# A change to a kernel

A Trainium2 kernel in raw Bass. Each change is traced through the code before it is run; then its result is given, and at the end why.

## The inputs

From the reference program:

~~~python
kernel_name = 'mk_sandwich_d2_jaxref_r8_2c8213'
~~~

The reference program's inputs, by name, type and shape:

~~~text
L0_attn_x: float32 [1, 1024, 256]
L0_attn_w_qkv: float32 [6144, 256]
L0_attn_w_out: float32 [256, 2048]
L0_ffn_W_up: float32 [1024, 256]
L0_ffn_W_gate: float32 [1024, 256]
L0_ffn_W_down: float32 [256, 1024]
L1_attn_Wdq: float32 [64, 256]
L1_attn_Wuq: float32 [256, 64]
L1_attn_Wdkv: float32 [64, 256]
L1_attn_Wuk: float32 [256, 64]
L1_attn_Wuv: float32 [256, 64]
L1_attn_Wo: float32 [256, 256]
L1_ffn_lut: float32 [16]
L1_ffn_gate_idx: int32 [688, 256]
L1_ffn_up_idx: int32 [688, 256]
L1_ffn_down_idx: int32 [256, 688]
~~~

## The kernel

This version passes the check below. Parts that the changes do not touch are left out, as marked.

~~~python
from contextlib import ExitStack
import concourse.bass as bass
from concourse import mybir
F32 = mybir.dt.float32
F32R = mybir.dt.float32r
I32 = mybir.dt.int32
BF16 = mybir.dt.bfloat16
F16 = mybir.dt.float16
ALU = mybir.AluOpType
ACT = mybir.ActivationFunctionType
AX = mybir.AxisListType
P = 128
NT = 8
D = 256
# ... lines 15 to 21 left out
SCALE0 = 128.0 ** -0.5
NEG = -(2.0 ** 100)
E_UP = 2.0 ** 15
X_UP = 2.0 ** 11
# ... lines 26 to 28 left out
WB = 6
NA = 7
class Signal:
    def __init__(self, sem, ended, by, step=1):
        self.sem, self.ended, self.by, self.step, self.n, self.at = sem, ended, by, step, 0, {}
    def mark(self, *key):
        self.n += self.step
        self.at[key] = self.n
        if self.step == 1:
            self.ended[self.by] = (self.sem, self.n)
        return self.sem, self.n
# ... lines 40 to 43 left out
class Waits:
    def __init__(self, engine):
        self.engine, self.passed = engine, {}
    def wait_ge(self, sem, value):
        if self.passed.get(sem.name, 0) < value:
            self.passed[sem.name] = value
            self.engine.wait_ge(sem, value)
# ... lines 51 to 54 left out
def f32(ap):
    return ap.bitcast(F32)
# ... lines 57 to 64 left out
def merge(a, b):
    sa, sb = sum(c for c, f in a), sum(c for c, f in b)
    todo, done_a, done_b = [], 0.0, 0.0
    a, b = list(a), list(b)
    while a or b:
        if a and (not b or done_a * sb <= done_b * sa):
            done_a += a[0][0]
            todo.append(a.pop(0))
        else:
            done_b += b[0][0]
            todo.append(b.pop(0))
# ... lines 76 to 79 left out
def order_of_heads():
# ... lines 81 to 85 left out
        others += [("ternary", m, c) for c in range(4)]
        for step, n in zip(others, (4, 1, 1, 1, 2, 2, 1, 1, 1, 2)):
            prep += [step] + width[:n]
            del width[:n]
    prep += width
# ... lines 91 to 97 stand in the diff
              ("v", 0, 0), ("v", 0, 1)]
    todo = []
    for step in before:
        what, j = step[0], int(step[1])
        if what == "t":
            todo.append(("stats", 0, 1, 4 * j, 4))
        elif what == "n":
# ... lines 105 to 114 stand in the diff
        elif what == "v":
            todo.append((("square_wv", "norm_wv", "scale_wv", "turn_norm", "split_wv")[j], 0))
        elif what in "Xxy":
            todo.append(project(*firsts[j])["Xxy".index(what)])
        else:
            todo.append(({"S": "scores", "M": "max", "e": "exp", "i": "row_inv", "h": "cast_e", "l": "rest_e"}[what], 0, j))
    todo += [("load_wv", 2), ("split_wo", 0), ("load_wo", 1), ("square_wv", 2)]
    loads = []
    order = ("i3 f0 F0 h3 A7 M0 l3 S0 p0 e0 X0 x0 i0 h0 M1 e1 S1 x1 O0 y0 l0 S2 X1 o0 i1 p1 w1 y1 w0 h1 S3 M2 "
             "p4 A0 A1 X2 A2 A3 l1 p2 e2 x2 i2 A4 M3 A5 A6 h2 y2 l2 w2 p3 e3").split()
    last_but_one = [s for step in order for s in {"O0": ("O0", "O1"), "o0": ("o0", "o1")}.get(step, (step,))]
    last = ("i3 h3 L0 w3 l3 A7 L1 L2 f0 L6 L3 F0 w4 A0 L4 A1 L5 A2 A3 A4 L7 A5 A6 w5").split()
    end = ("A7 U0 f0 F0 o0 O0 O1 U1 o1").split()
    orders = {NU - 2: last_but_one, NU - 1: last, NU: end}
    slots = ["p0", "p1", "p2", "p3", "p4"]
    out0 = [("norm_out", 1, t) for t in range(4)]
    in0 = [("norm_in", 1, t) for t in range(4)]
    beside = {"L0": [("stats", 1, 0, 0, 4)], "L1": out0[0:2], "L2": out0[2:4], "L3": [("stats", 1, 1, 0, 4)],
# ... lines 133 to 140 stand in the diff
    for u in range(NU + 1):
        g, r = u // 4, u % 4
        h2 = 2 * g
        proj = ([("qk", h2, 0, 1), ("v", h2, 2), ("v", h2, 3)],
                [("qk", h2 + 1, 0, 1), ("v", h2 + 2, 0), ("v", h2 + 2, 1)],
                [("qk", h2 + 2, 1, 0), ("qk", h2 + 2, 0, 0), ("qk", h2 + 2, 1, 1)],
                [("qk", h2 + 3, 1, 0), ("qk", h2 + 3, 0, 0), ("qk", h2 + 3, 1, 1)])[r]
        proj = [at for at in proj if at[1] < H0 and u < NU]
        for step in orders.get(u, order):
            what, j = step[0], int(step[1])
            if what in "SMe":
                todo.append(({"S": "scores", "M": "max", "e": "exp"}[what], u + 1, j))
            elif what in "ihl":
                todo.append(({"i": "row_inv", "h": "cast_e", "l": "rest_e"}[what], u if j == 3 else u + 1, j))
            elif what == "A" and j < NA:
                todo.append(("attend", u, j))
            elif what == "A" and u > 0:
                todo.append(("attend", u - 1, j))
            elif what in "fF" and u > 0:
                todo.append(({"f": "finish_hi", "F": "finish_lo"}[what], u - 1))
            elif what in "Oo" and r < 2 and g > 0:
                todo.append(({"O": "out_proj", "o": "out_add"}[what], g - 1, 1, j if u == NU else r))
            elif what in "Oo" and r >= 2:
                todo.append(({"O": "out_proj", "o": "out_add"}[what], g, 0, 1 if j else r - 2))
            elif what in "Xxy" and j < len(proj):
                todo.append(project(*proj[j])["Xxy".index(what)])
# ... lines 167 to 175 stand in the diff
                left = len(slots) * (NU - 1 - u) - slots.index(step)
                n = -(-len(prep) // max(1, left))
                todo += prep[:n]
                del prep[:n]
            todo += beside.get(step, [])
    return todo + [("reuse", "heads")]
def hidden_steps(f, steps):
    todo, unsplit, early = [], [], {(0, 0, 0), (0, 1, 0), (1, 0, 0), (1, 1, 0)}
    second = False
    for step in steps:
        if step[0] == "hidden":
            e, half = step[1:]
            if (f, e, half) not in early:
                todo.append(("up_gate", f, e, half))
            todo.append(("hidden", f, e, half))
            unsplit.append((e, half))
            if half == 0 or second:
                while len(unsplit) > 1:
                    todo.append(("split_hidden", f, *unsplit.pop(0)))
        elif step[0] == "split":
            while unsplit:
                todo.append(("split_hidden", f, *unsplit.pop(0)))
        else:
            todo.append(step)
# ... lines 200 to 203 left out
    todo = [("stats", b1, 0, 4, 4), ("values_zero",), ("maxima_zero",), ("hidden", 0, 0), ("hidden", 1, 0)]
# ... lines 205 to 215 left out
def norms(what, b, t0, n):
    return [(what, b, t) for t in range(t0, t0 + n)]
def order_of_latent():
    def proj(p):
        return [(0.75 * (1 + which), ("project", p, which, half)) for half in range(2) for which in range(2)]
# ... lines 221 to 225 left out
    def ahead(g):
# ... lines 227 to 233 left out
        k, half = SEQ3[i]
        return 0.2 + 0.1 * (4 * half + 4 - max(k, 4 * half))
    def behind(g):
        todo = []
        for k in range(10):
            if k < 8:
                todo += [(0.2 + 0.1 * (8 - k), ("weights", 4 * g + j, k)) for j in (0, 1)]
# ... lines 241 to 259 left out
        todo = []
# ... lines 261 to 275 left out
    todo = [("down", 0, 2), ("down", 0, 3), ("stats", 2, 0, 4, 2), ("latent", 1, 0)]
# ... lines 277 to 299 left out
    todo = [("hidden", 0, 0)] + norms("norm_out", 3, 4, 4) + [("hidden", 1, 0), ("stats", 3, 1, 4, 2),
            ("stats", 3, 1, 6, 2), ("hidden", 2, 0), ("hidden", 3, 0)] + norms("norm_in", 3, 4, 4)
# ... lines 302 to 307 left out
def build(nc, a, out):
    with ExitStack() as top:
        ended = {}
        def signal(name, by, step=1):
# ... lines 312 to 314 left out
        def sbuf(ctx, name, shape, dt=F32):
            return ctx.enter_context(nc.sbuf_tensor(name, shape, dt))
        ps = top.enter_context(nc.psum_tensor("ps", [P, 8, 512], F32))
        X = sbuf(top, "X", [P, NT, D])
# ... lines 319 to 338 left out
        with ExitStack() as ctx:
            VH, VL = (sbuf(ctx, n, [P, 2, NT, 256], F16) for n in ("VH", "VL"))
            wqr = sbuf(ctx, "wqr", [P, 2, 2, 256])
            wqh, wql = (sbuf(ctx, n, [P, 2, 2, 256], F16) for n in ("wqh", "wql"))
            wsq = sbuf(ctx, "wsq", [P, 2, P])
            wsum, wnorm, wpow, wfac = (sbuf(ctx, n, [P, 4]) for n in ("wsum", "wnorm", "wpow", "wfac"))
            q_unit = sbuf(ctx, "q_unit", [P, 8])
# ... lines 346 to 350 left out
            ones = sbuf(ctx, "ones", [P, P], F32R)
# ... lines 352 to 418 left out
        TABLES = [(wdn[:, 2 * c:2 * c + 2, :].rearrange("p a n -> p (a n)"),
# ... lines 420 to 422 left out
        def index_tile(t):
            n = TABLES[t][2]
            return (prw[:, 0:n], wgu[:, 3, 0:n])[t % 2].bitcast(I32)
        ident_in, lut_in, pat_in, mask_in = (landing(n) for n in ("ident_in", "lut_in", "pat_in", "mask_in"))
        x_in = [landing(f"x_in{i}") for i in range(2)]
        wv_in, wo_in, raw_in = (landing(n) for n in ("wv_in", "wo_in", "raw_in"))
        wqk_in = [landing(f"wqk_in{i}") for i in range(2)]
        index_in = [landing(f"index_in{i}") for i in range(2)]
# ... lines 431 to 444 left out
        q_squared, q_normed, q_scaled, q_back = (
            signal(n, by) for n, by in (("q_squared", "ACT"), ("q_normed", "PE"), ("q_scaled", "POOL"), ("q_back", "POOL")))
        q_norm, q_power, q_factor = (signal(n, "DVE") for n in ("q_norm", "q_power", "q_factor"))
# ... lines 448 to 450 left out
        qkv_lo, maxed, e_lo, o_lo, inverted = (signal(n, "DVE") for n in ("qkv_lo", "maxed", "e_lo", "o_lo", "inverted"))
# ... lines 452 to 486 left out
        BANK = {}
# ... lines 488 to 498 left out
        def take_work(step, release):
            i = 0 if attending or last_taken[0] < last_taken[1] else 1
            count["work"] += 1
            last_taken[i] = count["work"]
            BANK[step] = (i, free_work[i])
            free_work[i] = release
# ... lines 505 to 517 left out
        def mark_norms(what, *at):
            if what == "stats":
                b, o, t0, n = at
# ... lines 521 to 531 left out
                ln_neg.mark(b, o, t0)
                token = ln_shift.mark(b, o, t0)
                for t in range(t0, t0 + n):
# ... lines 535 to 547 left out
        for t in range(2):
            index_in[t].mark(t)
        lut_started = 1
        for x in x_in:
# ... lines 552 to 554 left out
        wqk_in[0].mark(0)
        wqk_in[1].mark(1)
# ... lines 557 to 560 left out
        for step in HEADS:
# ... lines 562 to 568 left out
            elif what in ("split_wqk", "split_wv", "split_wo"):
                kind, h = what.replace("split_w", ""), at[0]
                w_hi.mark(kind, h)
                w_lo.mark(kind, h)
            elif what == "load_wqk":
                wqk_in[at[0] % 2].mark(*at)
# ... lines 575 to 578 left out
            elif what in ("qk", "v"):
# ... lines 580 to 582 left out
            elif what in ("qk_lo", "v_lo"):
                qkv_lo.mark(what[:-3], *at)
# ... lines 585 to 591 left out
                sum_down.mark(*at)
                inverted.mark(*at)
            elif what == "cast_e":
                e_hi.mark(*at)
            elif what == "rest_e":
# ... lines 597 to 613 stand in the diff
                v_scaled.mark(*at)
            elif what == "norm_wv":
                v_normed.mark(*at)
                v_norm.mark(*at)
                v_power.mark(*at)
                v_factor.mark(*at)
            elif what == "turn_norm":
# ... lines 621 to 643 left out
            elif what == "lut":
                t, v = at
                if v == 0 and 1 <= t < 6:
                    index_in[(t + 1) % 2].mark(t + 1)
# ... lines 648 to 658 left out
        for step in HEADS:
            what, at = step[0], step[1:]
            if what == "turn_in":
                for k in range(2):
                    take_work((*step, k), x_lo[at[0], k, at[1]])
            elif what in ("qk", "v"):
                take_work(step, qkv_lo[step])
# ... lines 666 to 672 left out
                OB_FREE[at[0]] = free_work[1]
                attending = True
            elif what == "finish_lo" and at[0] < NU - 1:
                free_work[1] = o_lo[at]
                attending = False
# ... lines 678 to 684 stand in the diff
                take_work(step, v_unit[at])
            elif what == "out_proj":
                take_work(step, o_added[at])
            elif what == "threshold":
                take_work(step, threshold[at[0], 0])
# ... lines 690 to 730 left out
        for step in FFN0:
# ... lines 732 to 772 left out
        for step in LATENT:
# ... lines 774 to 800 left out
            elif what == "project":
                p, which, half = at
# ... lines 803 to 888 left out
        for step in FFN1:
# ... lines 890 to 901 left out
        def up_products(f, e, cs):
            es = slice(e * P, e * P + P)
            for o in range(2):
                pairs = []
                for k in range(2):
                    if f == 0:
                        w = TU[o].rearrange("p (k n) -> p k n", k=2)
                        pairs += [(w[:, k, es], x[:, k, cs], tern_wide(o)) for x in (XH, XL)]
                    else:
                        m = 2 * o + k
                        pairs += [(w[:, es], x[:, k, cs], gu_lo[m])
# ... lines 913 to 917 left out
                return [(x, dn0[:, e, :], tern_wide(2)) for x in (hh, hl)]
            return [(x, w, dn_lo[e]) for x, w in ((hh, DN[e]), (hh, DL[e]), (hl, DN[e]))]
        block = top.enter_context(nc.Block())
        @block.sync
# ... lines 922 to 931 stand in the diff
                if what == "load_wqk":
                    h, = at
                    w.wait_ge(*w_lo["qk", h - 2])
                    e.dma_start(wqr[:, h % 2, :, :], a["wqk"][:, h, :, :]).then_inc(wqk_in[h % 2].sem, 16)
# ... lines 936 to 960 left out
            for t0, n in ((0, 4), (4, 2), (6, 1), (7, 1)):
                w.wait_ge(*x_added[4, t0 + n - 1])
                e.dma_start(o_v[:, t0:t0 + n, :], X[:, t0:t0 + n, :]).then_inc(x_out.sem, 16)
            w.wait_ge(*x_out[3])
        @block.tensor
        def _(e):
# ... lines 967 to 981 left out
            def up_gate(b, f, n, half):
# ... lines 983 to 986 left out
                for o, pairs in up_products(f, n, slice(half * 512, half * 512 + 512)):
# ... lines 988 to 991 left out
            def down(f, j):
# ... lines 993 to 995 left out
                for i in range(2):
                    ts = slice((2 * j + i) % 4 * P, (2 * j + i) % 4 * P + P)
# ... lines 998 to 1006 left out
            for step in HEADS:
                what, at = step[0], step[1:]
                if what == "turn_in":
                    turn_in(*at, WB)
                elif what == "qk":
                    h, which, half = at
                    i, freed = BANK[step]
                    b, ws, cs = h % 2, slice(which * P, which * P + P), slice(half * 512, half * 512 + 512)
                    w.each([freed])
                    w.wait_ge(*w_lo["qk", h])
                    w.wait_ge(*x_lo[0, 1, half])
                    for k in range(2):
                        mm = three(ps[:, WB + i, :], wqh[:, b, k, ws], wql[:, b, k, ws], xh[:, k, cs], xl[:, k, cs],
                                   k == 0, k == 1)
                    mm.then_inc(projected.sem, 1)
                elif what == "v":
                    h, j = at
                    i, freed = BANK[step]
                    bank = ps[:, WB + i, :]
# ... lines 1026 to 1028 left out
                    for i in range(2):
                        ts = slice((2 * j + i) * P, (2 * j + i + 1) * P)
# ... lines 1031 to 1034 left out
                elif what == "scores":
# ... lines 1036 to 1038 left out
                    b, qs = h % 2, slice((4 * half + j) * P, (4 * half + j + 1) * P)
                    w.each([freed])
                    w.wait_ge(*qkv_lo["qk", h, 0, half])
                    w.wait_ge(*qkv_lo["qk", h, 1, 0])
                    w.wait_ge(*qkv_lo["qk", h, 1, 1])
                    for c in range(2):
                        cs = slice(c * 512, c * 512 + 512)
# ... lines 1046 to 1057 stand in the diff
                    i, freed = BANK[step]
                    w.each([freed])
                    w.wait_ge(*ones_in[0])
                    w.wait_ge(*v_squared[h])
                    for k in range(2):
                        mm = e.matmul(ps[:, WB + i, 0:256], ones[:, :], wvs[:, k, :], start=k == 0, stop=k == 1)
                    mm.then_inc(v_normed.sem, 1)
                elif what == "turn_norm":
# ... lines 1066 to 1069 left out
                    for k in range(2):
                        mm = e.transpose(ps[:, WB + i, k * P:k * P + P], vp[:, k * P:k * P + P], ident[:, :])
                    mm.then_inc(norm_turned.sem, 1)
                elif what == "attend":
                    u, k = at
                    h = unit(u)[0]
                    b, vs_ = (h // 2) % 2, slice((h % 2) * P, (h % 2) * P + P)
                    for j in range(4):
                        w.wait_ge(*e_turned[(4 * u + j) % NE_RING][u, j])
                    w.wait_ge(*qkv_lo["v", h - h % 2, k // 2])
# ... lines 1080 to 1084 left out
                elif what == "out_proj":
                    g, half, c = at
                    i, freed = BANK[step]
                    bank = ps[:, WB + i, :]
                    w.each([freed])
                    for i in range(2):
                        ts = slice((2 * c + i) * P, (2 * c + i + 1) * P)
# ... lines 1092 to 1098 left out
                elif what == "threshold":
# ... lines 1100 to 1104 left out
                    e.matmul(ps[:, WB + i, 0:4], f32(ones[:, :]), tsum[:, 4 * m:4 * m + 4],
# ... lines 1106 to 1135 left out
            for step in LATENT:
# ... lines 1137 to 1145 left out
                elif what == "latent":
                    m, half = at
                    i, freed = BANK[step]
                    cs = slice(half * 512, half * 512 + 512)
# ... lines 1150 to 1165 left out
                elif what == "project":
                    p, which, half = at
                    i, freed = BANK[step]
                    cs = slice(half * 512, half * 512 + 512)
                    w.each([freed])
                    w.wait_ge(*c_split[which, half])
# ... lines 1172 to 1269 left out
        def _(e):
# ... lines 1271 to 1275 left out
            def norm_in(b, t):
                w.wait_ge(*ln_shift[b, 1, "tile", t])
                e.activation(XN[:, t, :], X[:, t, :], ACT.Identity, bias=nb[:, 1, t:t + 1],
                             scale=rs[:, 1, t:t + 1]).then_inc(in_normed.sem, 1)
            def turn_in(b, half, bank_of):
                for k in range(2):
                    i = BANK["turn_in", b, half, k][0]
                    w.wait_ge(*x_turned[b, k, half])
                    if b == 0:
                        e.mul(xh[:, k, half * 512:half * 512 + 512], ps[:, bank_of + i, :], X_UP).then_inc(x_hi.sem, 1)
# ... lines 1286 to 1309 left out
            for step in HEADS:
                what, at = step[0], step[1:]
                if what == "norm_out":
                    norm_out(*at)
                elif what == "norm_in":
                    norm_in(*at)
# ... lines 1316 to 1331 stand in the diff
                    if h >= 2:
                        w.wait_ge(*projected["qk", h - 2, 0, 1])
                    e.copy(wqh[:, h % 2, :, :], wqr[:, h % 2, :, :]).then_inc(w_hi.sem, 1)
                elif what == "split_wv":
                    h, = at
# ... lines 1337 to 1344 left out
                        w.wait_ge(*o_projected[(h - NWO) // 2, 1, 1])
                    e.copy(woh[:, h % NWO, :], wor[:, :]).then_inc(w_hi.sem, 1)
                elif what == "qk_hi":
                    h, which, half = at
                    bank, cs = ps[:, WB + BANK[("qk", *at)][0], :], slice(half * 512, half * 512 + 512)
# ... lines 1350 to 1356 stand in the diff
                    bank = ps[:, WB + BANK[("v", *at)][0], :].rearrange("p (i n) -> p i n", i=2)
                    w.wait_ge(*projected[("v", *at)])
                    if h >= 4:
                        w.wait_ge(*attended[2 * (h - 4) + 3, 7])
                    e.mul(VH[:, (h // 2) % 2, 2 * j:2 * j + 2, :], bank, 1.0 / X_UP).then_inc(qkv_hi.sem, 1)
                elif what == "exp":
# ... lines 1363 to 1368 left out
                    e.activation(bank, bank, ACT.Exp, bias=nmax[:, c:c + 1], scale=1.0,
                                 accum_out=rsum[:, c:c + 1]).then_inc(exped.sem, 1)
# ... lines 1371 to 1388 left out
                elif what == "abs_sum":
                    m, c = at
                    w.wait_ge(*raw_in[m])
                    e.activation(tern[:, m, c * 512:c * 512 + 512], raw[:, c * 512:c * 512 + 512], ACT.Abs,
                                 accum_out=tsum[:, 4 * m + c:4 * m + c + 1]).then_inc(abs_summed.sem, 1)
# ... lines 1394 to 1423 left out
            for step in LATENT:
# ... lines 1425 to 1443 left out
                elif what == "values":
# ... lines 1445 to 1447 left out
                    w.wait_ge(*zeroed["ones"])
                    e.copy(vx4[:, t, :, 1:17], src[:, :, 1:17]).then_inc(v_set.sem, 1)
                elif what == "project":
                    p, which, half = at
# ... lines 1452 to 1454 left out
                    w.wait_ge(*l1_projected[p, which, half])
# ... lines 1456 to 1462 left out
                elif what == "weights":
# ... lines 1464 to 1467 left out
                    for c, n in cuts(wide):
                        n1 = min(n, wide - c)
# ... lines 1470 to 1482 left out
                elif what in ("combine", "combine3") and step in YS_BUSY:
                    g, k = (at[0], at[1]) if what == "combine" else (3, at[0])
                    half = k // 4
                    cs = slice(512 * half, 512 * half + 512)
                    w.wait_ge(*combined[g, k, half, 3])
                    w.each([YS_BUSY[step]])
                    e.copy(YS[:, cs], YB[:, cs]).then_inc(y_copied.sem, 1)
# ... lines 1490 to 1504 left out
        def _(e):
            w = Waits(e)
            def stats(b, o, t0, n):
                ts = slice(t0, t0 + n)
                for t in range(t0, t0 + n):
                    src = downed_tile(t) if b == 4 else (XN, X)[o][:, t, :]
                    w.wait_ge(*ln_ready(b, o, t))
                    e.bn_stats(st[:, o, t, :], src).then_inc(bn_stat.sem, 1)
                for t in range(t0, t0 + n):
                    w.wait_ge(*bn_stat[b, o, t0 + n - 1])
                    e.bn_aggr(mv[:, o, t, :], st[:, o, t, :]).then_inc(bn_mean.sem, 1)
                w.wait_ge(*bn_mean[b, o, t0 + n - 1])
                e.tensor_scalar(ve[:, o, ts], mv[:, o, ts, 1], LN_EPS, None, ALU.add).then_inc(ln_var.sem, 1)
                if b == 4:
                    for t in range(t0, t0 + n):
# ... lines 1520 to 1522 left out
                e.tensor_scalar(nm[:, o, ts], mv[:, o, ts, 0], -1.0, None, ALU.mult).then_inc(ln_neg.sem, 1)
            def norm_last(t):
                w.wait_ge(*ln_scale[4, 0, "tile", t])
                w.wait_ge(*centred[t])
                e.scalar_tensor_tensor(out=X[:, t, :], in0=XN[:, t, :], scalar=rs[:, 0, t:t + 1], in1=X[:, t, :],
                                       op0=ALU.mult, op1=ALU.add).then_inc(x_added.sem, 1)
            def norm_out(b, t):
                w.wait_ge(*out_normed[b, t])
                e.tensor_tensor(X[:, t, :], X[:, t, :], XN[:, t, :], ALU.add).then_inc(x_added.sem, 1)
            def turn_in(b, half, bank_of):
                cs = slice(half * 512, half * 512 + 512)
                for k in range(2):
                    i = BANK["turn_in", b, half, k][0]
                    w.wait_ge(*x_hi[b, k, half])
                    if b == 0:
                        e.scalar_tensor_tensor(out=xl[:, k, cs], in0=ps[:, bank_of + i, :], scalar=X_UP,
                                               in1=xh[:, k, cs], op0=ALU.mult, op1=ALU.subtract).then_inc(x_lo.sem, 1)
                        continue
                    e.tensor_tensor(XL[:, k, cs], ps[:, bank_of + i, :], f32(XH[:, k, cs]),
                                    ALU.subtract).then_inc(x_lo.sem, 1)
            def hidden(f, n, half):
# ... lines 1544 to 1548 left out
                e.scalar_tensor_tensor(out=HF[f][:, r, :], in0=ps[:, 2 * r + 1, :], scalar=SCALES[f][1],
                                       in1=SI[f][:, r, :], op0=ALU.mult, op1=ALU.mult).then_inc(h_mul.sem, 1)
# ... lines 1551 to 1557 left out
            for step in HEADS:
# ... lines 1559 to 1561 left out
                elif what == "norm_out":
                    norm_out(*at)
                elif what == "turn_in":
                    turn_in(*at, WB)
                elif what == "qk_lo":
# ... lines 1567 to 1573 stand in the diff
                    e.scalar_tensor_tensor(out=lo[:, h % 2, cs], in0=bank, scalar=UNIT(h, which),
                                           in1=f32(hi[:, h % 2, cs]), op0=ALU.mult,
                                           op1=ALU.subtract).then_inc(qkv_lo.sem, 1)
                elif what == "v_lo":
                    h, j = at
                    b, js = (h // 2) % 2, slice(2 * j, 2 * j + 2)
                    bank = ps[:, WB + BANK[("v", *at)][0], :].rearrange("p (i n) -> p i n", i=2)
# ... lines 1581 to 1583 left out
                    e.scalar_tensor_tensor(out=VL[:, b, js, :], in0=bank, scalar=1.0 / X_UP, in1=VH[:, b, js, :],
                                           op0=ALU.mult, op1=ALU.subtract).then_inc(qkv_lo.sem, 1)
                elif what == "max":
# ... lines 1587 to 1591 left out
                    e.tensor_reduce(nmax[:, c:c + 1], SB(u, j), AX.X, ALU.max,
                                    negate=True).then_inc(maxed.sem, 1)
                elif what == "row_inv":
# ... lines 1595 to 1599 left out
                    e.tensor_scalar(rsc[:, c:c + 1], rsum[:, c:c + 1], 1.0 / E_UP, None, ALU.mult).then_inc(sum_down.sem, 1)
                    w.wait_ge(*sum_down[u, j])
                    e.reciprocal(rinv[:, c:c + 1], rsc[:, c:c + 1]).then_inc(inverted.sem, 1)
                elif what == "rest_e":
# ... lines 1604 to 1606 left out
                    e.scalar_tensor_tensor(out=EP[:, n % NE_RING, 1, :], in0=SB(u, j),
                                           scalar=rinv[:, c:c + 1], in1=EP[:, n % NE_RING, 0, :], op0=ALU.mult,
                                           op1=ALU.subtract).then_inc(e_lo.sem, 1)
                elif what == "out_add":
                    g, half, c = at
                    t = 4 * half + 2 * c
                    src = ps[:, WB + BANK["out_proj", g, half, c][0], :].rearrange("p (i n) -> p i n", i=2)
                    w.wait_ge(*o_projected[at])
                    if g == 0:
                        w.wait_ge(*x_turned[0, 1, 1])
                        e.tensor_copy(XN[:, t:t + 2, :], src).then_inc(o_added.sem, 1)
                    else:
# ... lines 1619 to 1637 stand in the diff
                    w.wait_ge(*v_normed[h])
                    if h >= 2:
                        w.wait_ge(*norm_turned[h - 2])
                        w.wait_ge(*v_scaled[h - 2])
                    e.tensor_scalar(vs[:, :], ps[:, WB + BANK[step][0], 0:256], 2.0 ** -100, None,
                                    ALU.max).then_inc(v_norm.sem, 1)
                    w.wait_ge(*v_norm[h])
                    e.tensor_scalar(vp[:, :].bitcast(I32), vs[:, :].bitcast(I32), 24, 23, ALU.logical_shift_right,
                                    ALU.logical_shift_left).then_inc(v_power.sem, 1)
                    w.wait_ge(*v_power[h])
                    e.tensor_scalar(vs[:, :].bitcast(I32), vp[:, :].bitcast(I32), -1.0, float(201 << 23), ALU.mult,
                                    ALU.add).then_inc(v_factor.sem, 1)
                elif what == "turn_norm":
# ... lines 1651 to 1656 left out
                    e.tensor_scalar(vinv[:, b, :], ps[:, WB + BANK[step][0], 0:256:128], 2.0 ** 38, None,
                                    ALU.mult).then_inc(v_unit.sem, 1)
                elif what == "finish_lo":
# ... lines 1660 to 1665 left out
                    e.scalar_tensor_tensor(out=OL[:, u % 4, :], in0=OB(u), scalar=vinv[:, h // 2 % 2, h % 2:h % 2 + 1],
                                           in1=f32(OH[:, u % 4, :]), op0=ALU.mult, op1=ALU.subtract).then_inc(o_lo.sem, 1)
                elif what == "threshold":
                    m, = at
                    w.wait_ge(*all_summed[m])
                    e.tensor_reduce(tsc[:, 12 + m:13 + m], ps[:, WB + BANK[step][0], 0:4], AX.X,
                                    ALU.add).then_inc(threshold.sem, 1)
                    w.wait_ge(*threshold[m, 0])
                    e.tensor_scalar(tsc[:, m:m + 1], tsc[:, 12 + m:13 + m], 1.0 / (D * NE), Q_EPS,
                                    ALU.mult, ALU.add).then_inc(threshold.sem, 1)
                    w.wait_ge(*threshold[m, 1])
                    e.tensor_scalar(tsc[:, 4 + m:5 + m], tsc[:, m:m + 1], 0.5, None,
                                    ALU.mult).then_inc(threshold.sem, 1)
                    e.tensor_scalar(tsc[:, 8 + m:9 + m], tsc[:, m:m + 1], -0.5, None,
                                    ALU.mult).then_inc(threshold.sem, 1)
                elif what == "ternary":
                    m, c = at
                    cs = slice(c * 512, c * 512 + 512)
                    part = tern[:, m, cs]
                    w.wait_ge(*threshold[m, 3])
                    e.tensor_scalar(part, raw[:, cs], tsc[:, 8 + m:9 + m], None, ALU.is_lt).then_inc(compared.sem, 1)
                    w.wait_ge(*compared[at])
                    e.scalar_tensor_tensor(out=part, in0=raw[:, cs], scalar=tsc[:, 4 + m:5 + m], in1=part, op0=ALU.is_gt,
                                           op1=ALU.subtract).then_inc(tern_set.sem, 1)
                elif what == "lut":
                    t, v = at
                    dst, _, n = TABLES[t]
                    if v % 4 == 3:
                        continue
                    w.wait_ge(*index_in[t % 2][t])
                    if v == 0:
# ... lines 1697 to 1701 left out
                        e.tensor_scalar(dst, index_tile(t), 0.0, lut[:, 0:1], ALU.is_equal,
                                        ALU.mult).then_inc(picked.sem, 1)
                    else:
                        w.each([SUMS[step]])
                        e.tensor_scalar(ptm[:, v % 2, 0:n], index_tile(t), float(v), lut[:, v:v + 1], ALU.is_equal,
                                        ALU.mult).then_inc(picked.sem, 1)
# ... lines 1708 to 1712 left out
            for step in FFN0:
# ... lines 1714 to 1724 left out
                elif what == "fold_k":
                    cs = slice(at[0] * 512, at[0] * 512 + 512)
# ... lines 1727 to 1736 left out
            for step in LATENT:
# ... lines 1738 to 1754 left out
                elif what == "project":
                    p, which, half = at
                    r, cs = R1_OF[step][0], slice(half * 512, half * 512 + 512)
# ... lines 1758 to 1792 left out
                elif what == "shift":
                    p, half = at
                    cs = slice(512 * half, 512 * half + 512)
# ... lines 1796 to 1801 left out
                elif what == "heads_out":
# ... lines 1803 to 1812 left out
                    e.tensor_tensor(dst, y[:, :, :, 1:17], r16, ALU.mult).then_inc(y_set.sem, 1)
# ... lines 1814 to 1844 left out
        def _(e):
            w = Waits(e)
            def stats(b, o, t0, n):
                ts = slice(t0, t0 + n)
                w.wait_ge(*ln_var[b, o, t0])
                w.wait_ge(*half_set[0])
                if ("stats", b, o, t0, n) in POOL_DONE:
                    w.wait_ge(*POOL_DONE["stats", b, o, t0, n])
# ... lines 1853 to 1855 left out
                w.wait_ge(*ln_scale[b, o, t0])
                w.wait_ge(*ln_neg[b, o, t0])
                e.tensor_tensor(nb[:, o, ts], nm[:, o, ts], rs[:, o, ts], ALU.mult).then_inc(ln_shift.sem, 1)
            def keys_zero(step, i):
# ... lines 1860 to 1863 left out
                for hh in range(2):
                    rows = slice(64 - 64 * hh, 128 - 64 * hh)
                    if hh == 1:
                        w.wait_ge(*zeroed["keys", i, 0])
# ... lines 1868 to 1896 stand in the diff
                    w.wait_ge(*q_scaled[h])
                    e.tensor_tensor(wql[:, h % 2, :, :], wqr[:, h % 2, :, :], wqh[:, h % 2, :, :],
                                    ALU.subtract).then_inc(w_lo.sem, 1)
                elif what == "square_wv":
# ... lines 1901 to 1904 left out
                    e.tensor_tensor(wvs[:, :, :], wvr[:, :, :], wvr[:, :, :], ALU.mult).then_inc(v_squared.sem, 1)
                elif what == "scale_wv":
# ... lines 1907 to 1910 left out
                    e.tensor_tensor(wvr[:, :, :], wvr[:, :, :], factors, ALU.mult).then_inc(v_scaled.sem, 1)
                elif what == "split_wv":
# ... lines 1913 to 1926 left out
                elif what == "lut":
                    t, v = at
                    dst, _, n = TABLES[t]
                    if v == 0:
                        if 1 <= t < 6:
                            w.wait_ge(*lut_added[t - 1, 15])
                            e.dma_start(index_tile(t + 1), TABLES[t + 1][1]).then_inc(index_in[(t + 1) % 2].sem, 16)
                    else:
                        if v % 4 == 3:
                            w.wait_ge(*index_in[t % 2][t])
                            w.wait_ge(*lut_in[0])
                            w.each([SUMS[step]])
                            e.tensor_scalar(ptm[:, 1, 0:n], index_tile(t), float(v), lut[:, v:v + 1], ALU.is_equal,
                                            ALU.mult).then_inc(picked_g.sem, 1)
# ... lines 1941 to 1975 left out
            for step in LATENT:
# ... lines 1977 to 1983 left out
                elif what == "project" and at[0] > 0 and at[1] == 1:
                    p, _, half = at
                    r, r2, cs = R1_OF[step][0], R2_OF[step][0], slice(half * 512, half * 512 + 512)
# ... lines 1987 to 2090 left out
~~~

## The check

Each version is built for the chip and then run in the instruction-level simulator with its race detector on. The run must end, and the outputs must be finite and agree with the reference within bounds. A version can fail by a data race, a semaphore race, a deadlock, NaN or inf, wrong values, a read of memory that it has not written, or a refusal by the build. The simulator fills memory that was never written with NaN and refuses most reads of bytes that still belong to an earlier tile.

## Change 1, to the kernel above

~~~diff
--- before.py
+++ after.py
@@ -91,7 +91,7 @@
     prep += [("lut", t, v) for t in range(3, tables) for v in range(16)]
     def project(what, *at):
         return [(what, *at), (what + "_hi", *at), (what + "_lo", *at)]
-    before = ("t0 t1 n0 n1 n2 n3 k0 K0 n4 n5 n6 T0 Q0 v0 n7 T1 X0 x0 y0 Q1 X1 y1 X2 y2 x1 x2 x3 e0 v1 h0 S0 M0 "
+    before = ("t0 k0 K0 g0 n0 n1 Q0 n2 n3 T0 t1 k1 K1 g1 X0 x0 y0 X1 n4 n5 n6 n7 T1 Q1 v0 I0 I1 y1 X2 y2 x1 x2 x3 e0 v1 h0 S0 M0 "
              "v2 y3 e1 X3 x4 S1 i0 v3 M1 X4 S2 v4 e2 l0 M2 i1 i2 y4 x5 M3 S3 X5 y5 h2 l2 l1 h1 X6 X7 e3 y6 y7 "
              "x7 x6").split()
     firsts = [("qk", 0, 1, 0), ("qk", 0, 0, 0), ("qk", 0, 1, 1), ("qk", 1, 1, 0), ("qk", 1, 0, 0), ("qk", 1, 1, 1),
@@ -105,10 +105,10 @@
             todo.append(("norm_in", 0, j))
         elif what == "T":
             todo.append(("turn_in", 0, j))
-        elif what == "k":
-            todo.append(("square_wqk", j))
-        elif what == "K":
-            todo.append(("norm_wqk", j))
+        elif what in "kKg":
+            todo.append(({"k": "square_wqk", "K": "norm_wqk", "g": "scale_wqk"}[what], j, 1))
+        elif what == "I":
+            todo.append(("load_index", j))
         elif what == "Q":
             todo.append(("split_wqk", j))
             todo.append(("load_wqk", j + 2))
@@ -133,8 +133,8 @@
               "L4": in0[0:2], "L5": in0[2:4], "L6": [("silu_table", 0)], "L7": [("turn_in", 1, 0)],
               "w3": [("tern_wide", 0)], "w4": [("tern_wide", 1)], "w5": [("tern_wide", 2)],
               "U0": [("up_gate", 0, 0, 0)], "U1": [("up_gate", 0, 1, 0)]}
-    weights = {(0, "w0"): [("norm_wv", 2)], (0, "w1"): [("scale_wv", 2), ("square_wqk", 2)],
-               (0, "w2"): [("turn_norm", 2), ("split_wv", 2), ("norm_wqk", 2)],
+    weights = {(0, "w0"): [("norm_wv", 2)], (0, "w1"): [("scale_wv", 2), ("square_wqk", 2, 2)],
+               (0, "w2"): [("turn_norm", 2), ("split_wv", 2), ("norm_wqk", 2, 2), ("scale_wqk", 2, 2)],
                (1, "w0"): [("split_wqk", 2)], (1, "w2"): [("split_wo", 1)], (2, "w0"): [("split_wqk", 3)],
                (3, "w1"): [("split_wo", 2)], (3, "w2"): [("square_wv", 4)]}
     after = {"split_wqk": ("load_wqk", 2), "split_wv": ("load_wv", 2), "split_wo": ("load_wo", 1)}
@@ -167,9 +167,9 @@
             if step == "l1":
                 todo += loads
                 loads = []
-            for kind, ahead in weights.get((r, step), []):
+            for kind, ahead, *n in weights.get((r, step), []):
                 if h2 + ahead < H0:
-                    todo.append((kind, h2 + ahead))
+                    todo.append((kind, h2 + ahead, *n))
                     if kind in after and h2 + ahead + after[kind][1] < H0:
                         loads.append((after[kind][0], h2 + ahead + after[kind][1]))
             if step in slots and u > 0 and prep:
@@ -597,17 +597,19 @@
                 e_lo.mark(*at)
                 e_turned[(4 * at[0] + at[1]) % NE_RING].mark(*at)
             elif what == "square_wqk":
-                for i in range(4):
-                    q_squared.mark(*at, i)
+                for h in range(at[0], sum(at)):
+                    q_squared.mark(h, 0)
+                    q_squared.mark(h, 1)
             elif what == "norm_wqk":
-                q_normed.mark(*at)
-                q_norm.mark(*at)
-                q_power.mark(*at)
-                q_factor.mark(*at)
-                q_scaled.mark(*at)
-                q_scaled.mark(at[0] + 1)
+                for x in (q_normed, q_norm, q_power, q_factor):
+                    x.mark(sum(at) - 1)
+                    x.at[at[0],] = x.n
+            elif what == "scale_wqk":
+                for h in range(at[0], sum(at)):
+                    q_scaled.mark(h)
                 for i in range(2):
-                    q_back.mark(*at, i)
+                    q_back.mark(sum(at) - 1, i)
+                    q_back.at[at[0], i] = q_back.n
             elif what == "square_wv":
                 v_squared.mark(*at)
             elif what == "scale_wv":
@@ -678,7 +680,7 @@
                 count["work"] += 1
                 last_taken[1] = count["work"]
             elif what == "norm_wqk":
-                take_work(step, q_norm[at])
+                take_work(step, q_norm[at[0]])
             elif what == "norm_wv":
                 take_work(step, v_norm[at])
             elif what == "turn_norm":
@@ -922,10 +924,10 @@
         def _(e):
             w = Waits(e)
             x_v = a["x"].rearrange("a (t p) d -> p (a t) d", p=P)
-            for i in range(2):
-                e.dma_start(X[:, 4 * i:4 * i + 4, :], x_v[:, 4 * i:4 * i + 4, :]).then_inc(x_in[i].sem, 16)
+            e.dma_start(X[:, 0:4, :], x_v[:, 0:4, :]).then_inc(x_in[0].sem, 16)
             for h in range(2):
                 e.dma_start(wqr[:, h, :, :], a["wqk"][:, h, :, :]).then_inc(wqk_in[h].sem, 16)
+            e.dma_start(X[:, 4:8, :], x_v[:, 4:8, :]).then_inc(x_in[1].sem, 16)
             e.dma_start(wvr[:, :, :], a["wv"][:, 0, :, :]).then_inc(wv_in.sem, 16)
             e.dma_start(wor[:, :], a["wo"][:, 0, :]).then_inc(wo_in.sem, 16)
             for what, *at in HEADS:
@@ -1046,12 +1048,13 @@
                         mm = three(SB(u, j)[:, cs], QH[:, b, qs], QL[:, b, qs], KH[:, b, cs], KL[:, b, cs], True, True)
                     mm.then_inc(scored.sem, 1)
                 elif what == "norm_wqk":
-                    h, = at
+                    h, n = at
                     i, freed = BANK[step]
                     w.each([freed])
                     w.wait_ge(*ones_in[0])
-                    w.wait_ge(*q_squared[h, 3])
-                    e.matmul(ps[:, WB + i, 0:4], f32(ones[:, :]), wsum[:, :], start=True,
+                    w.wait_ge(*q_squared[h + n - 1, 1])
+                    cs = slice(h % 2 * 2, (h % 2 + n) * 2)
+                    e.matmul(ps[:, WB + i, cs], f32(ones[:, :]), wsum[:, cs], start=True,
                              stop=True).then_inc(q_normed.sem, 1)
                 elif what == "norm_wv":
                     h, = at
@@ -1316,16 +1319,16 @@
                 elif what == "turn_in":
                     turn_in(*at, WB)
                 elif what == "square_wqk":
-                    h, = at
-                    if h >= 2:
-                        w.wait_ge(*q_normed[h - 2])
-                        w.wait_ge(*q_squared[h - 2, 3])
-                    for i in range(4):
-                        w.wait_ge(*wqk_in[i // 2][h + i // 2])
-                        if i > 0:
-                            w.wait_ge(*q_squared[h, i - 1])
-                        e.activation(wsq[:, :, :], wqr[:, i // 2, :, i % 2 * P:i % 2 * P + P], ACT.Square,
-                                     accum_out=wsum[:, i:i + 1]).then_inc(q_squared.sem, 1)
+                    h0, n = at
+                    for h in range(h0, h0 + n):
+                        w.wait_ge(*wqk_in[h % 2][h])
+                        if h >= 2:
+                            w.wait_ge(*q_normed[h - 2])
+                        for i in range(2):
+                            if h + i > 0:
+                                w.wait_ge(*q_squared[h - 1 + i, 1 - i])
+                            e.activation(wsq[:, :, :], wqr[:, h % 2, :, i * P:i * P + P], ACT.Square,
+                                         accum_out=wsum[:, 2 * (h % 2) + i:2 * (h % 2) + i + 1]).then_inc(q_squared.sem, 1)
                 elif what == "split_wqk":
                     h, = at
                     w.wait_ge(*q_scaled[h])
@@ -1350,7 +1353,7 @@
                     w.wait_ge(*projected[("qk", *at)])
                     if h >= 2:
                         w.wait_ge(*scored[unit_of(h - 2, (half, 1)[which]), 3])
-                    w.wait_ge(*q_back[h - h % 2, which])
+                    w.wait_ge(*q_back[h, which])
                     e.mul((QH, KH)[which][:, h % 2, cs], bank, UNIT(h, which)).then_inc(qkv_hi.sem, 1)
                 elif what == "v_hi":
                     h, j = at
@@ -1567,7 +1570,7 @@
                     h, which, half = at
                     bank, cs = ps[:, WB + BANK[("qk", *at)][0], :], slice(half * 512, half * 512 + 512)
                     hi, lo = ((QH, QL), (KH, KL))[which]
-                    w.wait_ge(*q_back[h - h % 2, which])
+                    w.wait_ge(*q_back[h, which])
                     w.wait_ge(*qkv_hi[("qk", *at)])
                     if h >= 2:
                         w.wait_ge(*scored[unit_of(h - 2, (half, 1)[which]), 3])
@@ -1619,19 +1622,21 @@
                         w.wait_ge(*o_added[g - 1, half, c])
                         e.tensor_tensor(XN[:, t:t + 2, :], XN[:, t:t + 2, :], src, ALU.add).then_inc(o_added.sem, 1)
                 elif what == "norm_wqk":
-                    h, = at
+                    h, n = at
+                    cs = slice(h % 2 * 2, (h % 2 + n) * 2)
+                    norm, power, factor = (t[:, cs] for t in (wnorm, wpow, wfac))
                     w.wait_ge(*q_normed[h])
                     if h >= 2:
-                        w.wait_ge(*q_back[h - 2, 1])
-                    e.tensor_scalar(wnorm[:, :], ps[:, WB + BANK[step][0], 0:4], 2.0 ** -100, None,
+                        w.wait_ge(*q_back[h - 1, 1])
+                    e.tensor_scalar(norm, ps[:, WB + BANK[step][0], cs], 2.0 ** -100, None,
                                     ALU.max).then_inc(q_norm.sem, 1)
                     w.wait_ge(*q_norm[h])
-                    e.tensor_scalar(wpow[:, :].bitcast(I32), wnorm[:, :].bitcast(I32), 24, 23, ALU.logical_shift_right,
+                    e.tensor_scalar(power.bitcast(I32), norm.bitcast(I32), 24, 23, ALU.logical_shift_right,
                                     ALU.logical_shift_left).then_inc(q_power.sem, 1)
                     w.wait_ge(*q_power[h])
                     if h >= 2:
                         w.wait_ge(*q_scaled[h - 1])
-                    e.tensor_scalar(wfac[:, :].bitcast(I32), wpow[:, :].bitcast(I32), -1.0, float(201 << 23), ALU.mult,
+                    e.tensor_scalar(factor.bitcast(I32), power.bitcast(I32), -1.0, float(201 << 23), ALU.mult,
                                     ALU.add).then_inc(q_factor.sem, 1)
                 elif what == "norm_wv":
                     h, = at
@@ -1868,29 +1873,31 @@
                     e.memset(f32(KT[i][rows, hh, :]), 0.0).then_inc(zeroed.sem, 1)
             e.memset(mhalf[:, :], -0.5).then_inc(half_set.sem, 1)
             e.memset(f32(ones[:, :]), 1.0).then_inc(ones_in.sem, 1)
-            for t in range(2):
-                e.dma_start(index_tile(t), TABLES[t][1]).then_inc(index_in[t].sem, 16)
             for step in HEADS:
                 what, at = step[0], step[1:]
                 if what == "stats":
                     stats(*at)
-                elif what == "norm_wqk":
-                    h, = at
-                    w.wait_ge(*q_factor[h])
-                    w.wait_ge(*q_squared[h, 3])
-                    for i in range(2):
+                elif what == "load_index":
+                    t, = at
+                    e.dma_start(index_tile(t), TABLES[t][1]).then_inc(index_in[t].sem, 16)
+                elif what == "scale_wqk":
+                    h0, n = at
+                    w.wait_ge(*q_factor[h0])
+                    for h in range(h0, h0 + n):
+                        i = h % 2
                         factors = wfac[:, 2 * i:2 * i + 2].rearrange("p (k w n) -> p k w n", k=1, n=1)
                         weights = wqr[:, i, :, :].rearrange("p k (w n) -> p k w n", w=2)
+                        w.wait_ge(*q_squared[h, 1])
                         e.tensor_tensor(weights, weights, factors.broadcast_to([P, 2, 2, P]),
                                         ALU.mult).then_inc(q_scaled.sem, 1)
-                    o = 4 * (h // 2 % 2)
+                    o, i0, i1 = 4 * (h0 // 2 % 2), 2 * (h0 % 2), 2 * (h0 % 2 + n)
                     for i in range(2):
-                        if h >= 4:
-                            for half in range(2):
-                                w.wait_ge(*qkv_lo["qk", h - 4, i, half])
-                                w.wait_ge(*qkv_lo["qk", h - 3, i, half])
-                        e.tensor_scalar(q_unit[:, o + i:o + 4:2], wpow[:, i:4:2], (SCALE0, 1.0)[i] * 2.0 ** 53 / X_UP,
-                                        None, ALU.mult).then_inc(q_back.sem, 1)
+                        for h in range(h0 - 4, h0 - 4 + n):
+                            if h >= 0:
+                                for half in range(2):
+                                    w.wait_ge(*qkv_lo["qk", h, i, half])
+                        e.tensor_scalar(q_unit[:, o + i0 + i:o + i1:2], wpow[:, i0 + i:i1:2],
+                                        (SCALE0, 1.0)[i] * 2.0 ** 53 / X_UP, None, ALU.mult).then_inc(q_back.sem, 1)
                 elif what == "split_wqk":
                     h, = at
                     w.wait_ge(*w_hi["qk", h])
~~~

### Trace

**Step 1, the diff in order.**
- `before` string: the per-head steps k, K, g and I0/I1 are added. T1 now comes after X1, and y1 after T1. All engines take their HEADS order from it.
- Letter map: `square_wqk`, `norm_wqk`, `scale_wqk` carry (j, 1), and `load_index` is new.
- `weights` table and its loop: (2, 2) arguments, and a starred `n`.
- Marks: q_squared, q_normed, q_norm, q_power, q_factor, q_scaled, q_back are counted per (h, n).
- `take_work` for norm_wqk: the release is `q_norm[at[0]]`.
- Sync: the DMA of X[:, 4:8] moves after the two wqr loads.
- PE norm_wqk: matmul on a column slice of wsum into the work bank.
- ACT square_wqk: loop over heads, with wsq, wsum and wqr.
- ACT/DVE qk_hi and qk_lo: wait on `q_back[h, which]`.
- DVE norm_wqk: column slices of wnorm, wpow, wfac.
- Pool: the index DMAs become a step; scaling and q_unit become `scale_wqk`.

**Step 2, counts of the new marks.** For (0,1): `range(0, 1)` gives q_squared (0,0)=1 and (0,1)=2. For (1,1): 3 and 4. For (2,2): heads 2 and 3 give 5 to 8. ACT issues two activations per head in the same order, so the counts agree. The norm signals get one mark per step: 1, 2, 3, the third under key (3,) and also (2,) by `x.at[at[0],] = x.n`. One matmul and one op per signal issue, so they agree. `q_scaled` is marked per head, against one tensor_tensor per head. `q_back` is marked twice per step, against two tensor_scalar ops. For head 3, `q_normed[h - 2]` is key 1, which exists; for heads 4 and 5, keys 2 and 3 exist.

**Step 3, buffers of the norm path.** Can squares of head 1 hurt the matmul of head 0? Head 0 uses wsum columns 0:2 and head 1 uses 2:4, which are disjoint. Heads 2 and 3 wait `q_normed[0]` and `q_normed[1]`. The wsq rewrites are chained: at h=1, i=0 the wait is `q_squared[0, 1]`; at i=1, `q_squared[1, 0]`. The in-place scaling waits `q_squared[h, 1]`, so ACT has read wqr. On DVE the (2,2) step waits `q_back[1, 1]` before overwriting wnorm and wpow, and `q_scaled[1]` before wfac. These close.

**Step 4, q_unit slices.** Head 0: o=0, i0=0, i1=2, so columns 0:2:2 and 1:2:2, one element each: 0 and 1. Head 1: i0=2, i1=4, columns 2 and 3. Pair (2,2): o=4, columns 4 and 6, then 5 and 7. Pair (4,2) waits qkv_lo for heads 0 and 1. The columns written equal the ones the removed code wrote. The definition of UNIT is left out.

**Step 5, smaller hunks.** X[:, 4:8] is still signalled by `x_in[1]`; sync issues its first loads with no printed wait, so order there blocks nothing. `load_index` issues on Pool with the same index_in marks, which precede the HEADS loop, one per tile. Operands: fp32 matmul with 2 moving columns (4 in a pair step) into one bank, and DVE reading those columns of PSUM; both fit the Trainium skill's PSUM page, which lets VectorE read PSUM and a matmul write at most one bank.

**Step 6, the work banks under the new order.** Which bank does each PE step take, and who frees it? The rule is `i = 0 if attending or last_taken[0] < last_taken[1] else 1`, with `free_work[i] = release`. No attend step occurs yet. The starting values are left out, but the rule alternates whichever bank comes first. If the first is bank 1, in the order "t0 k0 K0 g0 n0 n1 Q0 n2 n3 T0 t1 k1 K1 g1 X0 x0 y0 X1 n4 n5 n6 n7 T1":
- K0: bank 1, released by q_norm[0].
- T0 k=0: bank 0, x_lo[0,0,0]. T0 k=1: bank 1, x_lo[0,1,0].
- K1: bank 0, q_norm[1].
- X0: bank 1, released by qkv_lo of ("qk",0,1,0), that is y0.
- X1: bank 0, released by qkv_lo of ("qk",0,0,0), that is y1.
- T1 k=0: bank 1, must wait for y0. T1 k=1: bank 0, must wait for y1.

Swapping the starting bank changes only the labels: the second transpose of T1 always shares X1's bank, since the two takes between them make one full turn.

**Step 7, who issues y1?** `y1` is `qk_lo` on DVE. In the new string T1 stands before "Q1 v0 I0 I1 y1", so DVE meets `turn_in(0, 1)` first. There, for k=1, it runs `w.wait_ge(*x_hi[b, k, half])` with x_hi[0,1,1]. That is incremented by ACT's turn_in, whose line is `w.wait_ge(*x_turned[b, k, half])`, x_turned[0,1,1]. It comes from the PE transposes of T1 k=1, which need X1's bank freed by y1. So PE waits for y1, ACT waits for PE, DVE waits for ACT, and y1 sits behind that wait on DVE's own queue.

Could the cycle be cut elsewhere? y1 also needs `qkv_hi` from x1, and x1 on ACT stands after "y1 X2 y2", also behind T1. ACT is therefore stuck before x1 too. A second cycle runs through ACT alone with PE.

**Step 8, does anything break the cycle?** The PE body of `turn_in` is left out, so its wait on the freed token is not printed. BANK carries that token, and every printed taker does `w.each([freed])`. Without the wait the transposes would overwrite X1's product before qk_hi reads it, which would be a fault too. The old string had T1 before X0, so the banks T1 took were released by T0's x_lo, already issued by DVE before T1. X0 and X1 were then taken from T1's x_lo, and y0 came before X2. The new string moves X0 and X1 ahead of T1 without moving x1 and y1. `return todo + [("reuse", "heads")]` keeps the list unsorted, and each engine walks it in order, so no reordering rescues it. X0 poses no problem: x0 and y0 both stand before T1.

**Step 9, weighing.** The signal counts, column slices and waits of the split norm path hold. The circular wait of T1's second transpose on y1 is independent of timing: PE, ACT and DVE stop early in the heads phase on every schedule, before any output is written. No earlier fault was found. The forecast is a deadlock.

Verdict before the run: it deadlocks (chance of passing: 4 in 100).

### Result

The version deadlocked.

~~~text
DeadlockException: Deadlock detected!
simulate(): machine quiescent with 24 timeline(s) still parked — deadlock:
  core 0 I-10813: parked on SemWait { wait: SyncWait { sync_type: semaphore, id: 136, ant_name: Some("w_hi"), wait_mode: sem_ge_imm, wait_value: Some(2), wait_reg: None }, receive_overhead_ns: 8 }
  core 0 I-486: parked on SemWait { wait: SyncWait { sync_type: semaphore, id: 165, ant_name: Some("qkv_lo"), wait_mode: sem_ge_imm, wait_value: Some(2), wait_reg: None }, receive_overhead_ns: 29 }
  core 0 I-5798: parked on SemWait { wait: SyncWait { sync_type: semaphore, id: 135, ant_name: Some("x_turned"), wait_mode: sem_ge_imm, wait_value: Some(4), wait_reg: None }, receive_overhead_ns: 8 }
[cut]
~~~

## Trying a fix

Steps 6 and 7 found this fault. The printed waits match: `x_turned` 4 is ACT's wait for T1's second transpose, and `qkv_lo` 2 is y1's count, wanted for X1's bank. `w_hi` 2 is Pool held at Q1, behind ACT. The rest is cut. x1 and y1 must precede T1; that keeps X1 early.

~~~diff
--- before.py
+++ after.py
@@ -92,5 +92,5 @@
     def project(what, *at):
         return [(what, *at), (what + "_hi", *at), (what + "_lo", *at)]
-    before = ("t0 k0 K0 g0 n0 n1 Q0 n2 n3 T0 t1 k1 K1 g1 X0 x0 y0 X1 n4 n5 n6 n7 T1 Q1 v0 I0 I1 y1 X2 y2 x1 x2 x3 e0 v1 h0 S0 M0 "
+    before = ("t0 k0 K0 g0 n0 n1 Q0 n2 n3 T0 t1 k1 K1 g1 X0 x0 y0 X1 x1 y1 n4 n5 n6 n7 T1 Q1 v0 I0 I1 X2 y2 x2 x3 e0 v1 h0 S0 M0 "
              "v2 y3 e1 X3 x4 S1 i0 v3 M1 X4 S2 v4 e2 l0 M2 i1 i2 y4 x5 M3 S3 X5 y5 h2 l2 l1 h1 X6 X7 e3 y6 y7 "
              "x7 x6").split()
~~~

X1 and x1 need the first half of x, head 0's split weights, `q_back[0, 0]` and, for X1's bank, `q_norm[1]`, all produced earlier in the string, so y1 can free the bank before DVE reaches T1. The order among the X steps, among the x steps and among the y steps stays, so their counts agree. The extra `norm_wqk` take still shifts later bank choices, and left-out code near attend or the index tiles may hide a second fault. Chance of passing: 86 in 100.

The patched version passed the check.

The run confirms that the patched order completes with correct values in the simulator; it was not run on a chip. The patch cures the fault: T1's takers now wait for releases already ahead of them on DVE's queue. It gives up running x1 and y1 after T1. "x1 and y1 must precede T1" is too strong, since moving X1 behind T1 would also break the cycle. That PE's T1 waits for the bank rests on left-out code.

## Why change 1 failed

The rule comes from the code: a bank's release, with every step that the release needs, has to stand on its engine's queue ahead of any wait that depends on the next taker.

Before the change T1 stood ahead of X0, so its banks were freed by T0's `x_lo`, which stands ahead of T1 on DVE's queue.

A chip would hang too: the waits are the program's own, and the Trainium skill's page on debugging hangs names unsatisfiable semaphore waits as a cause.

The trace in hindsight. The trace's forecast was right, by the true cause. Steps 6 and 7 decided it.

Step 6: "the two takes between them" is wrong. Only one take, T1 k=0, lies between X1 and T1 k=1; the shared bank still follows. Step 7: "A second cycle runs through ACT alone with PE" is wrong. That cycle also passes through y1 on DVE: PE waits for y1, y1 for x1 on ACT, ACT for PE.

Step 8: "every printed taker does `w.each([freed])`" says too much. For `v`, `turn_norm` and `threshold` the lines where that wait would stand are left out. Step 8 also rested on PE's `turn_in` body, which is left out; the message and the run of the patched version bear out that the wait exists. Step 6's starting bank was unseen but did not matter. Steps 2 to 5 are supported by the patched version, which passed with those hunks in place, though no run tested one of them alone. The trace named no second fault, and none showed.

To carry over. When a step order shared by all engines is rearranged around alternating PSUM banks, recompute which release each taker waits for, and check that the releasing step, with the steps it needs, stands on its own engine's queue ahead of any wait that depends on that taker.
